# A change to a kernel

A Trainium2 kernel in raw Bass. Each change is traced through the code before it is run; then its result is given, and at the end why.

## The inputs

From the reference program:

~~~python
kernel_name = 'mk_adj_preln_d2_adj_r2_643c5d'
_drawn_inputs = setup_inputs
def setup_inputs(seed: int=0):
    np.random.seed(seed)
    _w = jnp.asarray
    def _rec_inputs():
        import jax
        import jax.numpy as jnp
        _gk = jax.random.key(seed)
        x = -0.000929 + 1 * jax.random.normal(jax.random.fold_in(_gk, 1), (4096, 128), jnp.float32)
        _w = (1.0 + jnp.arange(4096, dtype=jnp.float32)) ** (-0.5)
        _w = _w / _w.mean()
        _pij = jnp.clip(0.00195312 * _w[:, None] * _w[None, :], 0.0, 1.0)
        _a = jax.random.uniform(jax.random.fold_in(_gk, 2), (4096, 4096)) < _pij
        _a = jnp.logical_or(_a, jnp.eye(4096, dtype=bool))
        _af = _a.astype(jnp.float32)
        _af = _af * jax.random.uniform(jax.random.fold_in(_gk, 3), (4096, 4096), jnp.float32, 0.05, 1)
        adj = _af
        return (x, adj)
    x, adj = _rec_inputs()
    def _L0_gnn_setup():
        import jax, jax.numpy as jnp
        import numpy as np
        N, E, D = (4096, 4096, 128)
        key = jax.random.key(seed)
        k1, k2 = jax.random.split(key)
        X = jax.random.normal(k1, (N, D), dtype=jnp.float32)
        H = jax.random.uniform(k2, (N, E), dtype=jnp.float32)
        return {'X': X, 'H': H}
    _L0_gnn_all = _L0_gnn_setup()
    _L0_gnn_in = {k: v for k, v in _L0_gnn_all.items() if k in ()}
    del _L0_gnn_all
    def _L1_gnn_setup():
        import jax, jax.numpy as jnp
        import numpy as np
        N = 8192
        U = 128
        AVG_DEGREE = 32
        key = jax.random.key(seed)
        kx, ka, kw = jax.random.split(key, 3)
        x = jax.random.normal(kx, (N, U), dtype=jnp.float32)
        adj = (jax.random.uniform(ka, (N, N)) < AVG_DEGREE / N).astype(jnp.float32)
        W = jax.random.normal(kw, (U, U), dtype=jnp.float32) * 0.05
        b = jnp.zeros((U,), dtype=jnp.float32)
        return {'x': x, 'adj': adj, 'W': W, 'b': b}
    _L1_gnn_all = _L1_gnn_setup()
    _L1_gnn_in = {k: v for k, v in _L1_gnn_all.items() if k in ('W', 'b')}
    del _L1_gnn_all
    return {'x': x, 'adj': adj, 'L1_gnn_W': _L1_gnn_in['W'], 'L1_gnn_b': _L1_gnn_in['b']}
def setup_inputs(seed=0):
    import zlib
    import numpy as np
    out = dict(_drawn_inputs(seed))
    spreads = {'L1_gnn_b': (0.0, 0.1)}
    factors = {}
    for name, (base, spread) in spreads.items():
        noise = np.random.default_rng([zlib.crc32(name.encode()), seed]).standard_normal(out[name].shape)
        drawn = base * np.exp(spread * noise) if base else spread * noise
        out[name] = jnp.asarray(drawn.astype(out[name].dtype))
    for name, factor in factors.items():
        out[name] = (out[name] * factor).astype(out[name].dtype)
    return out
~~~

## The kernel

This version passes the check below.

~~~python
import concourse.bass as bass
from concourse import mybir
from contextlib import ExitStack
P = 128
N = 4096
NT = N // P
EPS = 1e-5
FLT_MAX = 3.4028234663852886e38
QUARTERS = 4
QC = N // QUARTERS
PAIRS = NT // 2
RAW1 = 5
RISE = 14
RING1 = 5
HEAD = ((0, 4), (4, 16), (16, 32))
WHOLE1 = (0, 1, 4, 7, 10, 13, 15)
WHOLE1_LAST = (0, 1, 4, 7, 10, 12, 13, 14, 15)
WHOLE1_FIRST = (0, 1, 2, 3, 4, 5, 7, 10, 13, 15)
LATE_ROWS = (2, 3, 5)
SPLIT_ROWS = (6, 8, 9, 11, 12, 14) + LATE_ROWS
NODES_AT = (3, 6, 9, 12)
SB = 32
BC = QC // (P // SB)
GROUP = 512
GB = GROUP // SB
GROUPS = N // GROUP
UC = 2
QU = 4
QT = QU * UC
WHOLE3 = (0, 3, 6, 9, 12, 15)
SPLIT3 = tuple(j for j in range(QUARTERS * QU) if j not in WHOLE3)
RAW3 = 4
TURN = 5
RING3 = 3
ORDER = (0, 1, 2, 3, 4, 5, 6, 7, 7, 6, 0, 1, 2, 3, 4, 5)
FIRST = ((0, 0), (0, 1), (0, 2), (1, 0), (1, 1), (1, 2), (0, 3), (1, 3))
PIECES = FIRST + tuple((n, q) for n in range(2, 2 * GROUPS) for q in range(QUARTERS))
SWEEP2 = GROUPS * QUARTERS
UNITS3 = QU * len(PIECES)
EARLY3 = (60, 61, 62, 63)
AHEAD3 = (1, 2)
PIECE0_SP, PIECE0_ACT = (53, 55), (53, 56)
KEPT = range(SWEEP2, SWEEP2 + RAW3)
STORE_AT = (47, 55, 63)
SP_BLOCKS, ACT_BLOCKS = (0, 1), (2, 3)
def build(nc, x_in, adj, w_in, b_in, out):
    f32, f32r = mybir.dt.float32, mybir.dt.float32r
    ALU, ACT = mybir.AluOpType, mybir.ActivationFunctionType
    x_tiles = x_in.rearrange("(t p) d -> p t d", p=P)
    adj_tiles = adj.rearrange("(t p) c -> p t c", p=P)
    adj_blocks = adj.rearrange("(t p) c -> p t c", p=SB)
    nodes = "(q b m c) d -> q b c m d"
    x_nodes = x_in.rearrange(nodes, q=QUARTERS, b=P // SB, m=QT, c=SB)
    out_nodes = out.rearrange(nodes, q=QUARTERS, b=P // SB, m=QT, c=SB)
    ctx = ExitStack()
    with ctx:
        def sb(name, shape, dt=f32, into=ctx):
            return into.enter_context(nc.sbuf_tensor(name, shape, dt))
        def ps(name, shape):
            return ctx.enter_context(nc.psum_tensor(name, shape, f32))
        def sem(name):
            return ctx.enter_context(nc.semaphore(name))
        x = sb("x", [P, NT, P])
        ident = sb("ident", [P, P])
        w = sb("w", [P, P])
        bias = sb("bias", [P, P])
        ones = sb("ones", [P, 2])
        consts = sb("consts", [P, 3])
        f2_hi = sb("f2_hi", [P, UC * len(SPLIT3), P], f32r)
        f2_lo = sb("f2_lo", [P, UC * len(SPLIT3), P], f32r)
        f2_w = sb("f2_w", [P, UC * len(WHOLE3), P])
        stats = sb("stats", [P, 16, 6])
        mv = sb("mv", [P, NT, 2])
        norm = sb("norm", [P, 4, NT])
        deg, inv_deg = sb("deg", [P, QT]), sb("inv_deg", [P, QT])
        sweep1, sweep2 = ExitStack(), ExitStack()
        a_hi = sb("a_hi", [P, RING1, QC], f32r, into=sweep1)
        a_lo = sb("a_lo", [P, RING1, QC], f32r, into=sweep1)
        h_hi = sb("h_hi", [P, 2 * len(SPLIT_ROWS), P], f32r, into=sweep1)
        h_lo = sb("h_lo", [P, 2 * len(SPLIT_ROWS), P], f32r, into=sweep1)
        raw1 = sb("raw1", [P, RAW1, 2, QC], into=sweep1)
        h = sb("h", [P, NT, P], into=sweep1)
        msgT = sb("msgT", [P, QC], into=sweep1)
        degs = sb("degs", [P, QC], into=sweep1)
        u = sb("u", [P, QT, P], into=sweep1)
        sweep1.close()
        raw3 = {n: sb(f"raw3_{n}", [P, GB, BC], into=sweep2) for n in (1, 2)}
        at_hi = sb("at_hi", [P, RING3, UC, GROUP], f32r, into=sweep2)
        at_lo = sb("at_lo", [P, RING3, UC, GROUP], f32r, into=sweep2)
        spare = sb("spare", [P, 512], into=sweep2)
        raw3[3] = sb("raw3_3", [P, GB, BC], into=sweep2)
        f3_hi = sb("f3_hi", [P, UC * len(SPLIT3), P], f32r, into=sweep2)
        f3_lo = sb("f3_lo", [P, UC * len(SPLIT3), P], f32r, into=sweep2)
        f3_w = sb("f3_w", [P, UC * len(WHOLE3), P], into=sweep2)
        nT = sb("nT", [P, 2, QC], into=sweep2)
        zs = sb("zs", [P, 2, QT, P], into=sweep2)
        gap = sb("gap", [P, 5 * 512], into=sweep2)
        raw3[0] = sb("raw3_0", [P, GB, BC], into=sweep2)
        turned = sb("turned", [P, TURN, UC, GROUP], into=sweep2)
        sweep2.close()
        m_ps = ps("m_ps", [P, QC])
        dg = ps("dg", [P, 2, QC])
        tp = ps("tp", [P, 2, 512])
        x_loaded = [sem(f"x_loaded{b}") for b in range(len(HEAD))]
        nodes_loaded = [sem(f"nodes_loaded{q}") for q in range(QUARTERS)]
        w_loaded, b_loaded = sem("w_loaded"), sem("b_loaded")
        consts_set, consts_ready = sem("consts_set"), sem("consts_ready")
        raw1_loaded = [sem(f"raw1_loaded{n}") for n in range(RAW1)]
        mv_ready = sem("mv_ready")
        norm_ready = sem("norm_ready")
        h_ready = sem("h_ready")
        h_lo_ready = sem("h_lo_ready")
        late_rounded = sem("late_rounded")
        hi1_done, lo1_done = sem("hi1_done"), sem("lo1_done")
        deg_added = sem("deg_added")
        degs_ready = sem("degs_ready")
        main1_done, rest1_done = sem("main1_done"), sem("rest1_done")
        half_done = sem("half_done")
        msgT_copied = sem("msgT_copied")
        msg_turned = sem("msg_turned")
        inv_ready = sem("inv_ready")
        u_ready = sem("u_ready")
        relu_done = sem("relu_done")
        h2_ready = sem("h2_ready")
        dve_step, act_step, pool_step = sem("dve_step"), sem("act_step"), sem("pool_step")
        raw3_loaded = [sem(f"raw3_loaded{n}") for n in range(RAW3)]
        t3_done = sem("t3_done")
        hi3_done, lo3_done = sem("hi3_done"), sem("lo3_done")
        main3_done, rest3_done = sem("main3_done"), sem("rest3_done")
        n_copied = sem("n_copied")
        xw_done = sem("xw_done")
        z_ready = sem("z_ready")
        x1_split, x1_ready = sem("x1_split"), sem("x1_ready")
        silu_done = sem("silu_done")
        y_ready = sem("y_ready")
        y_out = [sem("y_out0"), sem("y_out1")]
        block = ctx.enter_context(nc.Block())
        def whole1(v):
            return v % PAIRS in {0: WHOLE1_FIRST, QUARTERS - 1: WHOLE1_LAST}.get(v // PAIRS, WHOLE1)
        splits1 = [v for v in range(QUARTERS * PAIRS) if not whole1(v)]
        def split1(v):
            return splits1.index(v)
        def split_before(v):
            return sum(s < v for s in splits1)
        def whole3(unit):
            return PIECES[unit // QU][1] * QU + unit % QU in WHOLE3
        splits3 = [unit for unit in range(UNITS3) if not whole3(unit)]
        def split3(unit):
            return splits3.index(unit)
        def last_unit(n):
            return max(QU * i + QU - 1 for i in range(len(PIECES)) if PIECES[i][0] == n)
        def first_unit(n):
            return min(QU * i for i in range(len(PIECES)) if PIECES[i][0] == n)
        def piece_loads(i):
            return i // RAW3 + (1 if i < SWEEP2 else 0)
        def pair_of(n):
            return n // 2
        def group_after(unit, later):
            ends = [n for n in range(2 * GROUPS) if last_unit(n) == unit - later]
            return ends[0] if ends else None
        def compact(tiles, kind):
            return UC * kind.index(tiles // UC) + tiles % UC
        def split_tiles(q):
            return sum(UC for j in SPLIT3 if j < q * QU)
        def turned_free(eng, unit):
            back = unit - TURN
            if back >= 0:
                if whole3(back):
                    eng.wait_ge(main3_done, back + 1)
                else:
                    eng.wait_ge(lo3_done, split3(back) + 1)
        def raw3_free(eng, i):
            if i in (1, 2):
                eng.wait_ge(main1_done, splits1[-1] + 1)
                eng.wait_ge(lo1_done, 2 * len(splits1))
                eng.wait_ge(rest1_done, len(splits1))
            elif i == 3:
                eng.wait_ge(main1_done, QUARTERS * PAIRS - 2)
                eng.wait_ge(deg_added, QUARTERS * PAIRS - 2)
            elif i >= RAW3:
                eng.wait_ge(t3_done, QU * (i - RAW3 + 1))
        def load3(eng, i, blocks):
            n, q = PIECES[i]
            rows = slice(ORDER[n] * GB, (ORDER[n] + 1) * GB)
            raw3_free(eng, i)
            for b in blocks:
                eng.dma_start(raw3[i % RAW3][b * SB:(b + 1) * SB],
                              adj_blocks[:, rows, q * QC + b * BC:q * QC + (b + 1) * BC])\
                   .then_inc(raw3_loaded[i % RAW3], 16)
        def parts(r):
            return (0, 1) if r == GROUPS - 1 else (0,)
        def tiles(r, part):
            n = QT // len(parts(r))
            return slice(part * n, (part + 1) * n)
        def store(eng, r, part, blocks):
            q, m = ORDER[2 * r] // 2, tiles(r, part)
            eng.wait_ge(y_ready, r - QUARTERS + part + 1)
            for b in blocks:
                eng.dma_start(out_nodes[q, b][:, m], zs[b * SB:(b + 1) * SB, r % 2, m]).then_inc(y_out[r % 2], 16)
        def turned_nodes(dst, half=None):
            blocks = slice(0, P // SB) if half is None else slice(2 * half, 2 * half + 2)
            return dst.rearrange("p (m b c) -> p b m c", b=P // SB, c=SB)[:, blocks]
        def natural(src):
            return src.rearrange("p (b m c) -> p b m c", m=QT, c=SB)
        @block.sync
        def _(sp):
            def load1(v):
                q, k = v // PAIRS, v % PAIRS
                if v >= RAW1:
                    back = v - RAW1
                    sp.wait_ge(deg_added, back + 1)
                    if whole1(back):
                        sp.wait_ge(main1_done, back + 1)
                    else:
                        sp.wait_ge(lo1_done, 2 * split1(back) + 2)
                sp.dma_start(raw1[:, v % RAW1], adj_tiles[:, 2 * k:2 * k + 2, q * QC:(q + 1) * QC])\
                  .then_inc(raw1_loaded[v % RAW1], 16)
            for b, (lo, hi) in enumerate(HEAD):
                sp.dma_start(h[:, lo:hi], x_tiles[:, lo:hi]).then_inc(x_loaded[b], 16)
                load1(b)
            for v in range(len(HEAD), QUARTERS * PAIRS):
                load1(v)
                if v in PIECE0_SP:
                    load3(sp, 0, SP_BLOCKS[PIECE0_SP.index(v):][:1])
                if v % PAIRS in NODES_AT:
                    q, b = v // PAIRS, NODES_AT.index(v % PAIRS)
                    sp.dma_start(x[b * SB:(b + 1) * SB, q * QT:(q + 1) * QT], x_nodes[q, b])\
                      .then_inc(nodes_loaded[q], 16)
            for i in range(1, len(PIECES)):
                if i not in KEPT:
                    load3(sp, i, SP_BLOCKS)
                if i in STORE_AT:
                    store(sp, GROUPS // 2 + STORE_AT.index(i), 0, range(P // SB))
            for part in parts(GROUPS - 1):
                store(sp, GROUPS - 1, part, SP_BLOCKS)
            for r in (0, 1):
                sp.wait_ge(y_out[r], 16 * (P // SB) * sum(len(parts(n)) for n in range(QUARTERS + r, GROUPS, 2)))
        @block.tensor
        def _(pe):
            def main1(v, half):
                q, k = v // PAIRS, v % PAIRS
                cols = slice(half * 512, (half + 1) * 512)
                acc = m_ps[:, cols]
                if half == 0:
                    pe.wait_ge(raw1_loaded[v % RAW1], 16 * (v // RAW1 + 1))
                    if whole1(v):
                        pe.wait_ge(h_ready, 2 * k + 2)
                    else:
                        pe.wait_ge(h_lo_ready, SPLIT_ROWS.index(k) + 1)
                if k == 0 and q > 0:
                    pe.wait_ge(msgT_copied, 2 * (q - 1) + half + 1)
                for i in range(2):
                    first = k == 0 and i == 0
                    if whole1(v):
                        last = k == PAIRS - 1 and i == 1 and whole1(v - 1)
                        mm = pe.matmul(acc, h[:, 2 * k + i], raw1[:, v % RAW1, i, cols], start=first, stop=last)
                    else:
                        r, s = 2 * SPLIT_ROWS.index(k) + i, 2 * split1(v) + i
                        if half == 0:
                            pe.wait_ge(hi1_done, s + 1)
                        pe.matmul(acc, h_hi[:, r], a_hi[:, s % RING1, cols], start=first, stop=False)
                        mm = pe.matmul(acc, h_lo[:, r], a_hi[:, s % RING1, cols], start=False, stop=False)
                if half == 1:
                    mm.then_inc(main1_done, 1)
                elif k == PAIRS - 1 and whole1(v - 1):
                    mm.then_inc(half_done, 1)
            def rest1(v, half):
                k = v % PAIRS
                cols = slice(half * 512, (half + 1) * 512)
                for i in range(2):
                    r, s = 2 * SPLIT_ROWS.index(k) + i, 2 * split1(v) + i
                    if half == 0:
                        pe.wait_ge(lo1_done, s + 1)
                    mm = pe.matmul(m_ps[:, cols], h_hi[:, r], a_lo[:, s % RING1, cols], start=False,
                                   stop=k == PAIRS - 2 and i == 1)
                if half == 0 and k == PAIRS - 2:
                    mm.then_inc(half_done, 1)
                if half == 1:
                    mm.then_inc(rest1_done, 1)
            def pair1(v):
                before = v % PAIRS > 0 and not whole1(v - 1)
                if v % PAIRS == PAIRS - 1:
                    for half in range(2):
                        main1(v, half)
                        if before:
                            rest1(v - 1, half)
                else:
                    main1(v, 0)
                    main1(v, 1)
                    if before:
                        rest1(v - 1, 0)
                        rest1(v - 1, 1)
            def turn_message(q, part):
                if part == 0:
                    pe.wait_ge(degs_ready, q + 1)
                    pe.wait_ge(u_ready, 2 * q)
                    for m in range(QT):
                        mm = pe.matmul(tp[:, 1, m:m + 1], degs[:, m * P:(m + 1) * P],
                                       ones[:, 0:1], start=True, stop=True)
                    mm.then_inc(msg_turned, 1)
                    pe.wait_ge(msgT_copied, 2 * q + 2)
                else:
                    pe.wait_ge(inv_ready, q + 1)
                for m in range(QT // 2):
                    t = part * (QT // 2) + m
                    mm = pe.transpose(tp[:, part, m * P:(m + 1) * P], msgT[:, t * P:(t + 1) * P], ident[:, :])
                mm.then_inc(msg_turned, 1)
            def main3(unit):
                n, q = PIECES[unit // QU]
                j = q * QU + unit % QU
                f_hi, f_lo, f_w = (f2_hi, f2_lo, f2_w) if n < GROUPS else (f3_hi, f3_lo, f3_w)
                acc = dg[:, 0, (n % 2) * 512:(n % 2 + 1) * 512]
                first = unit == first_unit(n)
                if first and n < 2:
                    pe.wait_ge(degs_ready, QUARTERS)
                elif first:
                    pe.wait_ge(n_copied, n - 1)
                if n == 0 and unit % QU == 0:
                    pe.wait_ge(h2_ready, q + 1)
                if n == GROUPS and unit % QU == 0:
                    pe.wait_ge(x1_ready, q + 1)
                if whole3(unit):
                    pe.wait_ge(t3_done, unit + 1)
                    for c in range(UC):
                        mm = pe.matmul(acc, f_w[:, UC * WHOLE3.index(j) + c], turned[:, unit % TURN, c],
                                       start=first and c == 0, stop=False)
                else:
                    s, r = split3(unit) % RING3, UC * SPLIT3.index(j)
                    pe.wait_ge(hi3_done, split3(unit) + 1)
                    for c in range(UC):
                        pe.matmul(acc, f_hi[:, r + c], at_hi[:, s, c], start=first and c == 0, stop=False)
                        mm = pe.matmul(acc, f_lo[:, r + c], at_hi[:, s, c], start=False, stop=False)
                mm.then_inc(main3_done, 1)
            def rest3(unit):
                n, q = PIECES[unit // QU]
                s, r = split3(unit) % RING3, UC * SPLIT3.index(q * QU + unit % QU)
                f_hi = f2_hi if n < GROUPS else f3_hi
                pe.wait_ge(lo3_done, split3(unit) + 1)
                for c in range(UC):
                    mm = pe.matmul(dg[:, 0, (n % 2) * 512:(n % 2 + 1) * 512], f_hi[:, r + c], at_lo[:, s, c],
                                   start=False, stop=unit + 1 == last_unit(n) and c == UC - 1)
                mm.then_inc(rest3_done, 1)
            def xw(r):
                pe.wait_ge(n_copied, 2 * r + 2)
                pe.wait_ge(z_ready, r)
                for part in parts(r):
                    for m in range(QT)[tiles(r, part)]:
                        mm = pe.matmul(m_ps[:, m * P:(m + 1) * P], nT[:, r % 2, m * P:(m + 1) * P], w[:, :],
                                       start=True, stop=True)
                    mm.then_inc(xw_done, 1)
            pe.wait_ge(consts_ready, 1)
            for _ in range(RISE):
                pe.matmul(tp[:, 0, 0:P], ident[:, :], ident[:, :], start=True, stop=True)
            for v in range(QUARTERS * PAIRS):
                pair1(v)
                if v >= PAIRS and v % PAIRS == 2:
                    turn_message(v // PAIRS - 1, 0)
                if v >= PAIRS and v % PAIRS == 9:
                    turn_message(v // PAIRS - 1, 1)
            pe.wait_ge(w_loaded, 16)
            for unit in range(UNITS3):
                main3(unit)
                if unit > 0 and not whole3(unit - 1):
                    rest3(unit - 1)
                if unit == 1:
                    turn_message(QUARTERS - 1, 0)
                if unit == 7:
                    turn_message(QUARTERS - 1, 1)
                ended = group_after(unit, 4)
                if ended is not None and ended % 2 == 1:
                    xw(pair_of(ended))
            xw(GROUPS - 1)
        @block.scalar
        def _(act):
            act.dma_start(w[:, :], w_in).then_inc(w_loaded, 16)
            act.dma_start(bias[:, :], b_in.rearrange("(a d) -> a d", a=1).to_broadcast([P, P])).then_inc(b_loaded, 16)
            def relu(dst, src, t):
                return act.activation(dst, src, ACT.Relu, bias=norm[:, 3, t:t + 1], scale=norm[:, 2, t:t + 1])
            def norm_rows(k):
                for b in range(len(HEAD)):
                    if HEAD[b][0] == 2 * k:
                        act.wait_ge(norm_ready, b + 1)
                for t in (2 * k, 2 * k + 1):
                    if k in splits1:
                        relu(h_hi[:, 2 * SPLIT_ROWS.index(k) + t % 2], h[:, t], t)
                    relu(h[:, t], h[:, t], t).then_inc(h_ready, 1)
            def round_late(k):
                r = 2 * SPLIT_ROWS.index(k)
                act.wait_ge(h_ready, 2 * k + 2)
                act.activation(h_hi[:, r:r + 2], h[:, 2 * k:2 * k + 2], ACT.Copy).then_inc(late_rounded, 1)
            def hi1(v):
                act.wait_ge(raw1_loaded[v % RAW1], 16 * (v // RAW1 + 1))
                for i in range(2):
                    s = 2 * split1(v) + i
                    if s >= RING1:
                        act.wait_ge(main1_done, splits1[(s - RING1) // 2] + 1)
                        act.wait_ge(lo1_done, s - RING1 + 1)
                    act.activation(a_hi[:, s % RING1], raw1[:, v % RAW1, i], ACT.Copy).then_inc(hi1_done, 1)
            def copy_message(q):
                act.wait_ge(msg_turned, 3 * q)
                act.wait_ge(half_done, q + 1)
                act.activation(turned_nodes(msgT[:, :], 0), natural(m_ps[:, 0:512]), ACT.Copy).then_inc(msgT_copied, 1)
                act.wait_ge(main1_done, (q + 1) * PAIRS)
                act.wait_ge(rest1_done, split_before((q + 1) * PAIRS))
                act.activation(turned_nodes(msgT[:, :], 1), natural(m_ps[:, 512:1024]), ACT.Copy).then_inc(msgT_copied, 1)
            def relu2(q):
                act.wait_ge(norm_ready, len(HEAD) + q + 1)
                act.wait_ge(h2_ready, q)
                for m in range(QT):
                    t = q * QT + m
                    if t // UC in SPLIT3:
                        relu(f2_hi[:, compact(t, SPLIT3)], x[:, t], t)
                        ins = relu(u[:, compact(t, SPLIT3) - split_tiles(q)], x[:, t], t)
                    else:
                        ins = relu(f2_w[:, compact(t, WHOLE3)], x[:, t], t)
                ins.then_inc(relu_done, 1)
            def hi3(unit):
                s = split3(unit)
                act.wait_ge(t3_done, unit + 1)
                if s == 0:
                    act.wait_ge(main1_done, splits1[-1] + 1)
                    act.wait_ge(rest1_done, len(splits1))
                if s >= RING3:
                    act.wait_ge(main3_done, splits3[s - RING3] + 1)
                    act.wait_ge(lo3_done, s - RING3 + 1)
                act.activation(at_hi[:, s % RING3], turned[:, unit % TURN], ACT.Copy).then_inc(hi3_done, 1)
            def copy_n(n):
                r = pair_of(n)
                act.wait_ge(main3_done, last_unit(n) + 1)
                act.wait_ge(rest3_done, split3(last_unit(n) - 1) + 1)
                act.wait_ge(xw_done, r - 1) if r >= 2 else None
                half = ORDER[n] % 2
                act.activation(turned_nodes(nT[:, r % 2], half),
                               natural(dg[:, 0, (n % 2) * 512:(n % 2 + 1) * 512]), ACT.Copy).then_inc(n_copied, 1)
            def silu(r, part=0):
                z = zs[:, r % 2, tiles(r, part)]
                act.wait_ge(z_ready, r + part + 1)
                act.activation(z, z, ACT.Silu).then_inc(silu_done, 1)
            def x1_hi(r):
                act.wait_ge(silu_done, r + 1)
                for mm in range(QU):
                    j, tiles = r * QU + mm, slice(UC * mm, UC * mm + UC)
                    dst = f3_w if j in WHOLE3 else f3_hi
                    at = UC * (WHOLE3 if j in WHOLE3 else SPLIT3).index(j)
                    ins = act.activation(dst[:, at:at + UC], zs[:, r % 2, tiles], ACT.Copy)
                ins.then_inc(x1_split, 1)
            normed = 0
            for v in splits1:
                while normed < PAIRS and normed < v + 3:
                    norm_rows(normed)
                    normed += 1
                if v == splits1[split_before(PAIRS)]:
                    for late in LATE_ROWS:
                        round_late(late)
                if v >= PAIRS and v == splits1[split_before(v // PAIRS * PAIRS)]:
                    copy_message(v // PAIRS - 1)
                hi1(v)
                if v >= 2 * PAIRS and v == splits1[split_before(v // PAIRS * PAIRS)]:
                    relu2(v // PAIRS - 2)
                if v in PIECE0_ACT:
                    load3(act, 0, ACT_BLOCKS[PIECE0_ACT.index(v):][:1])
            load3(act, 1, ACT_BLOCKS)
            load3(act, 2, ACT_BLOCKS)
            for unit in AHEAD3:
                hi3(unit)
            relu2(QUARTERS - 2)
            copy_message(QUARTERS - 1)
            for unit in range(UNITS3):
                if not whole3(unit) and unit not in AHEAD3:
                    hi3(unit)
                i = unit // QU + RAW3 - 1
                if unit == 1:
                    load3(act, 3, ACT_BLOCKS)
                if unit % QU == 0 and RAW3 <= i < len(PIECES) and i not in KEPT:
                    load3(act, i, ACT_BLOCKS)
                if unit == 17:
                    relu2(QUARTERS - 1)
                ended = group_after(unit, 4)
                if ended is not None:
                    copy_n(ended)
                ended = group_after(unit, 9)
                if ended is not None and ended % 2 == 1:
                    silu(pair_of(ended))
                    if ended < GROUPS:
                        x1_hi(pair_of(ended))
            copy_n(2 * GROUPS - 1)
            for part in parts(GROUPS - 1):
                silu(GROUPS - 1, part)
            for part in parts(GROUPS - 1):
                store(act, GROUPS - 1, part, ACT_BLOCKS)
        @block.vector
        def _(dve):
            count = [0]
            def step(ins):
                count[0] += 1
                ins.then_inc(dve_step, 1)
                dve.wait_ge(dve_step, count[0])
            def statistics(src, tiles, ready):
                dve.wait_ge(mv_ready, ready)
                for n, t in enumerate(tiles):
                    ins = dve.bn_stats(stats[:, n, :], src[:, t])
                step(ins)
                for n, t in enumerate(tiles):
                    ins = dve.bn_aggr(mv[:, t, :], stats[:, n, :])
                return ins
            def head(b):
                dve.wait_ge(x_loaded[b], 16)
                statistics(h, range(*HEAD[b]), b).then_inc(mv_ready, 1)
            def add_degrees(v):
                src = raw1[:, v % RAW1]
                dve.wait_ge(raw1_loaded[v % RAW1], 16 * (v // RAW1 + 1))
                if v % PAIRS == 0:
                    if v > 0:
                        dve.wait_ge(degs_ready, v // PAIRS)
                    dve.tensor_copy(dg[:, :, :], src).then_inc(deg_added, 1)
                else:
                    dve.wait_ge(deg_added, v)
                    dve.tensor_tensor(dg[:, :, :], src, dg[:, :, :], ALU.add).then_inc(deg_added, 1)
            def sum_degrees(q):
                dve.wait_ge(deg_added, (q + 1) * PAIRS)
                dve.wait_ge(msg_turned, 3 * q)
                total = turned_nodes(degs[:, :])
                step(dve.tensor_copy(total, natural(dg[:, 0, :])))
                dve.tensor_tensor(total, natural(dg[:, 1, :]), total, ALU.add).then_inc(degs_ready, 1)
            def invert(q):
                total, inv, finite = (tp[:, 1, n * QT:(n + 1) * QT] for n in range(3))
                clamped = deg[:, :]
                dve.wait_ge(msg_turned, 3 * q + 1)
                step(dve.reciprocal(inv, total))
                step(dve.tensor_scalar(clamped, inv, -FLT_MAX, FLT_MAX, ALU.max, ALU.min))
                step(dve.tensor_tensor(finite, inv, clamped, ALU.is_equal))
                dve.tensor_tensor(inv_deg[:, :], clamped, finite, ALU.mult).then_inc(inv_ready, 1)
            def add_message(q, part):
                dve.wait_ge(msg_turned, 3 * q + 2 + part)
                dve.wait_ge(inv_ready, q + 1)
                if part == 0:
                    dve.wait_ge(nodes_loaded[q], 16 * (P // SB))
                for m in range(QT // 2):
                    k = part * (QT // 2) + m
                    row = x[:, q * QT + k, :]
                    ins = dve.scalar_tensor_tensor(out=row, in0=tp[:, part, m * P:(m + 1) * P],
                                                   scalar=inv_deg[:, k:k + 1], in1=row, op0=ALU.mult, op1=ALU.add)
                ins.then_inc(u_ready, 1)
            def node_statistics(q, part):
                dve.wait_ge(u_ready, 2 * q + part + 1)
                k = q * QT + part * (QT // 2)
                ins = statistics(x, range(k, k + QT // 2), len(HEAD) + q)
                if part == 1:
                    ins.then_inc(mv_ready, 1)
            def turn3(unit):
                i, m = unit // QU, unit % QU * UC
                if unit % QU == 0:
                    dve.wait_ge(raw3_loaded[i % RAW3], 16 * (P // SB) * piece_loads(i))
                turned_free(dve, unit)
                src = raw3[i % RAW3][:, :, m * SB:(m + UC) * SB].rearrange("p t (m c) -> p m t c", c=SB)
                dst = turned[:, unit % TURN].rearrange("p m (t r) -> p m t r", r=SB)
                dve.transpose(dst, src).then_inc(t3_done, 1)
            def add_bias(r, part=0):
                m = tiles(r, part)
                dve.wait_ge(xw_done, r + part + 1)
                if r == 0:
                    dve.wait_ge(b_loaded, 16)
                if 2 <= r < QUARTERS + 2:
                    dve.wait_ge(x1_ready, r - 1)
                elif r >= QUARTERS + 2:
                    dve.wait_ge(y_out[r % 2], 16 * (P // SB))
                dve.tensor_tensor(zs[:, r % 2, m], m_ps[:, :].rearrange("p (t d) -> p t d", d=P)[:, m],
                                  bias[:, :].rearrange("p (a d) -> p a d", a=1)
                                  .to_broadcast([P, QT // len(parts(r)), P]), ALU.add).then_inc(z_ready, 1)
            def residual(r, part=0):
                q, m = ORDER[2 * r] // 2, tiles(r, part)
                y = zs[:, r % 2, m]
                dve.wait_ge(silu_done, r + part + 1)
                dve.tensor_tensor(y, y, x[:, q * QT:(q + 1) * QT][:, m], ALU.add).then_inc(y_ready, 1)
            head(0)
            head(1)
            for v in range(QUARTERS * PAIRS):
                add_degrees(v)
                if v == 0:
                    head(2)
                q, k = v // PAIRS - 1, v % PAIRS
                if q >= 0:
                    if k == 7:
                        invert(q)
                    if k == 8:
                        add_message(q, 0)
                    if k == 9:
                        node_statistics(q, 0)
                    if k == 12:
                        add_message(q, 1)
                    if k == 13:
                        node_statistics(q, 1)
                if k == PAIRS - 1:
                    sum_degrees(q + 1)
                if v in EARLY3:
                    turn3(EARLY3.index(v))
            last = QUARTERS - 1
            for unit in range(len(EARLY3), UNITS3):
                turn3(unit)
                if unit == 7:
                    invert(last)
                if unit == 8:
                    add_message(last, 0)
                if unit == 9:
                    node_statistics(last, 0)
                if unit == 12:
                    add_message(last, 1)
                if unit == 13:
                    node_statistics(last, 1)
                ended = group_after(unit, 9)
                if ended is not None and ended % 2 == 1:
                    add_bias(pair_of(ended))
                ended = group_after(unit, 14)
                if ended is not None and ended % 2 == 1 and ended >= GROUPS:
                    residual(pair_of(ended))
            for part in parts(GROUPS - 1):
                add_bias(GROUPS - 1, part)
            for part in parts(GROUPS - 1):
                residual(GROUPS - 1, part)
        @block.gpsimd
        def _(pool):
            for n, value in enumerate((EPS, -1.0, -0.5)):
                pool.memset(consts[:, n:n + 1], value)
            pool.memset(ones[:, :], 1.0)
            pool.memset(ident[:, :], 0.0).then_inc(consts_set, 1)
            pool.wait_ge(consts_set, 1)
            pool.affine_select(out=ident[:, :], in_=ident[:, :], compare_op=ALU.not_equal, fill=1.0,
                               base=0, pattern=[[-1, P]], channel_multiplier=1).then_inc(consts_ready, 1)
            def scale_shift(lo, hi, n):
                eps, minus, power = (consts[:, m:m + 1].to_broadcast([P, hi - lo]) for m in range(3))
                pool.wait_ge(mv_ready, n + 1)
                pool.tensor_tensor(norm[:, 0, lo:hi], mv[:, lo:hi, 1], eps, ALU.add)
                pool.tensor_tensor(norm[:, 1, lo:hi], mv[:, lo:hi, 0], minus, ALU.mult).then_inc(pool_step, 1)
                pool.wait_ge(pool_step, 2 * n + 1)
                pool.tensor_tensor(norm[:, 2, lo:hi], norm[:, 0, lo:hi], power, ALU.pow).then_inc(pool_step, 1)
                pool.wait_ge(pool_step, 2 * n + 2)
                pool.tensor_tensor(norm[:, 3, lo:hi], norm[:, 1, lo:hi], norm[:, 2, lo:hi], ALU.mult)\
                    .then_inc(norm_ready, 1)
            def lo_h(k):
                r = 2 * SPLIT_ROWS.index(k)
                pool.wait_ge(h_ready, 2 * k + 2)
                if k in LATE_ROWS:
                    pool.wait_ge(late_rounded, LATE_ROWS.index(k) + 1)
                pool.tensor_tensor(h_lo[:, r:r + 2], h[:, 2 * k:2 * k + 2], h_hi[:, r:r + 2].bitcast(f32),
                                   ALU.subtract).then_inc(h_lo_ready, 1)
            def lo1(v):
                for i in range(2):
                    s = 2 * split1(v) + i
                    pool.wait_ge(hi1_done, s + 1)
                    if s >= RING1:
                        pool.wait_ge(rest1_done, (s - RING1) // 2 + 1)
                    pool.tensor_tensor(a_lo[:, s % RING1], raw1[:, v % RAW1, i], a_hi[:, s % RING1].bitcast(f32),
                                       ALU.subtract).then_inc(lo1_done, 1)
            def lo_h2(q):
                tiles = slice(split_tiles(q), split_tiles(q + 1))
                pool.wait_ge(relu_done, q + 1)
                pool.tensor_tensor(f2_lo[:, tiles], u[:, 0:split_tiles(q + 1) - split_tiles(q)],
                                   f2_hi[:, tiles].bitcast(f32), ALU.subtract).then_inc(h2_ready, 1)
            def lo3(unit):
                s = split3(unit)
                pool.wait_ge(hi3_done, s + 1)
                if s >= RING3:
                    pool.wait_ge(rest3_done, s - RING3 + 1)
                pool.tensor_tensor(at_lo[:, s % RING3], turned[:, unit % TURN], at_hi[:, s % RING3].bitcast(f32),
                                   ALU.subtract).then_inc(lo3_done, 1)
            def lo_x1(r):
                pool.wait_ge(x1_split, r + 1)
                split = [mm for mm in range(QU) if r * QU + mm in SPLIT3]
                for mm in split:
                    at = UC * SPLIT3.index(r * QU + mm)
                    ins = pool.tensor_tensor(f3_lo[:, at:at + UC], zs[:, r % 2, UC * mm:UC * mm + UC],
                                             f3_hi[:, at:at + UC].bitcast(f32), ALU.subtract)
                ins.then_inc(x1_ready, 1)
            for b, (lo, hi) in enumerate(HEAD):
                scale_shift(lo, hi, b)
            for v in splits1:
                q, k = v // PAIRS, v % PAIRS
                if q == 0:
                    lo_h(k)
                if v == splits1[split_before(PAIRS)]:
                    for late in LATE_ROWS:
                        lo_h(late)
                lo1(v)
                if q >= 1 and k == 14:
                    scale_shift((q - 1) * QT, q * QT, len(HEAD) + q - 1)
                if q >= 2 and k == 3:
                    lo_h2(q - 2)
            scale_shift((QUARTERS - 2) * QT, (QUARTERS - 1) * QT, len(HEAD) + QUARTERS - 2)
            for unit in AHEAD3:
                lo3(unit)
            lo_h2(QUARTERS - 2)
            for unit in range(UNITS3):
                if not whole3(unit) and unit not in AHEAD3:
                    lo3(unit)
                if unit == 15:
                    scale_shift((QUARTERS - 1) * QT, NT, len(HEAD) + QUARTERS - 1)
                if unit == 18:
                    lo_h2(QUARTERS - 1)
                ended = group_after(unit, 10)
                if ended is not None and ended % 2 == 1 and ended < GROUPS:
                    lo_x1(pair_of(ended))
_INS = ["x", "adj", "L1_gnn_W", "L1_gnn_b"]
def kernel(**inputs):
    import numpy as _np
    import concourse.bacc as _bacc
    from concourse import mybir as _mybir
    from concourse.bass_utils import run_bass_kernel_spmd as _run
    nc = _bacc.Bacc("TRN2", target_bir_lowering=False, num_devices=1)
    arrays, args = {}, []
    for name in _INS:
        a = _np.ascontiguousarray(inputs[name])
        arrays[f"in_{name}_dram"] = a
        args.append(nc.dram_tensor(f"in_{name}_dram", a.shape, _mybir.dt.from_np(a.dtype), kind="ExternalInput").ap())
    args.append(nc.dram_tensor("out_dram", (N, P), _mybir.dt.float32, kind="ExternalOutput").ap())
    build(nc, *args)
    r = _run(nc, [arrays], core_ids=[0])
    return r.results[0]["out_dram"]
~~~

## The check

Each version is built for the chip and then run in the instruction-level simulator with its race detector on. The run must end, and the outputs must be finite and agree with the reference within bounds. A version can fail by a data race, a semaphore race, a deadlock, NaN or inf, wrong values, a read of memory that it has not written, or a refusal by the build. The simulator fills memory that was never written with NaN and refuses most reads of bytes that still belong to an earlier tile.

## Change 1, to the kernel above

~~~diff
--- before.py
+++ after.py
@@ -27,11 +27,13 @@
 UC = 2
 QU = 4
 QT = QU * UC
-WHOLE3 = (0, 3, 6, 9, 12, 15)
+WHOLE3 = (0, 5, 10, 15)
+DVE_EVEN, DVE_ODD = (3, 13), (3, 8, 13)
+DVE_LAG = 3
 SPLIT3 = tuple(j for j in range(QUARTERS * QU) if j not in WHOLE3)
 RAW3 = 4
 TURN = 5
-RING3 = 3
+RING3 = 4
 ORDER = (0, 1, 2, 3, 4, 5, 6, 7, 7, 6, 0, 1, 2, 3, 4, 5)
 FIRST = ((0, 0), (0, 1), (0, 2), (1, 0), (1, 1), (1, 2), (0, 3), (1, 3))
 PIECES = FIRST + tuple((n, q) for n in range(2, 2 * GROUPS) for q in range(QUARTERS))
@@ -62,8 +64,6 @@
             return ctx.enter_context(nc.semaphore(name))
         x = sb("x", [P, NT, P])
         ident = sb("ident", [P, P])
-        w = sb("w", [P, P])
-        bias = sb("bias", [P, P])
         ones = sb("ones", [P, 2])
         consts = sb("consts", [P, 3])
         f2_hi = sb("f2_hi", [P, UC * len(SPLIT3), P], f32r)
@@ -87,14 +87,15 @@
         raw3 = {n: sb(f"raw3_{n}", [P, GB, BC], into=sweep2) for n in (1, 2)}
         at_hi = sb("at_hi", [P, RING3, UC, GROUP], f32r, into=sweep2)
         at_lo = sb("at_lo", [P, RING3, UC, GROUP], f32r, into=sweep2)
-        spare = sb("spare", [P, 512], into=sweep2)
-        raw3[3] = sb("raw3_3", [P, GB, BC], into=sweep2)
         f3_hi = sb("f3_hi", [P, UC * len(SPLIT3), P], f32r, into=sweep2)
         f3_lo = sb("f3_lo", [P, UC * len(SPLIT3), P], f32r, into=sweep2)
+        w = sb("w", [P, P], into=sweep2)
+        bias = sb("bias", [P, P], into=sweep2)
+        spare = sb("spare", [P, 256], into=sweep2)
+        raw3[3] = sb("raw3_3", [P, GB, BC], into=sweep2)
         f3_w = sb("f3_w", [P, UC * len(WHOLE3), P], into=sweep2)
         nT = sb("nT", [P, 2, QC], into=sweep2)
         zs = sb("zs", [P, 2, QT, P], into=sweep2)
-        gap = sb("gap", [P, 5 * 512], into=sweep2)
         raw3[0] = sb("raw3_0", [P, GB, BC], into=sweep2)
         turned = sb("turned", [P, TURN, UC, GROUP], into=sweep2)
         sweep2.close()
@@ -125,7 +126,8 @@
         dve_step, act_step, pool_step = sem("dve_step"), sem("act_step"), sem("pool_step")
         raw3_loaded = [sem(f"raw3_loaded{n}") for n in range(RAW3)]
         t3_done = sem("t3_done")
-        hi3_done, lo3_done = sem("hi3_done"), sem("lo3_done")
+        hi3_done = sem("hi3_done")
+        lo3_pool, lo3_dve = sem("lo3_pool"), sem("lo3_dve")
         main3_done, rest3_done = sem("main3_done"), sem("rest3_done")
         n_copied = sem("n_copied")
         xw_done = sem("xw_done")
@@ -147,6 +149,26 @@
         splits3 = [unit for unit in range(UNITS3) if not whole3(unit)]
         def split3(unit):
             return splits3.index(unit)
+        def by_dve(unit):
+            n, q = PIECES[unit // QU]
+            return q * QU + unit % QU in (DVE_ODD if n % 2 else DVE_EVEN)
+        def wait_lo3(eng, unit):
+            mine = [s for s in splits3 if by_dve(s) == by_dve(unit)]
+            eng.wait_ge(lo3_dve if by_dve(unit) else lo3_pool, mine.index(unit) + 1)
+        def lo3(eng, unit):
+            s = split3(unit)
+            eng.wait_ge(hi3_done, s + 1)
+            if s == RING3 - 1:
+                eng.wait_ge(main1_done, QUARTERS * PAIRS - 3)
+                eng.wait_ge(deg_added, QUARTERS * PAIRS - 3)
+            if s >= RING3:
+                eng.wait_ge(rest3_done, s - RING3 + 1)
+            return eng.tensor_tensor(at_lo[:, s % RING3], turned_tile(unit), at_hi[:, s % RING3].bitcast(f32),
+                                     ALU.subtract)
+        def turned_tile(unit):
+            if by_dve(unit):
+                return dg[:, 1, :].rearrange("p (m r) -> p m r", m=UC)
+            return turned[:, unit % TURN]
         def last_unit(n):
             return max(QU * i + QU - 1 for i in range(len(PIECES)) if PIECES[i][0] == n)
         def first_unit(n):
@@ -164,19 +186,25 @@
             return sum(UC for j in SPLIT3 if j < q * QU)
         def turned_free(eng, unit):
             back = unit - TURN
-            if back >= 0:
+            if by_dve(unit):
+                earlier = [s for s in splits3 if by_dve(s) and s < unit]
+                if earlier:
+                    wait_lo3(eng, earlier[-1])
+                else:
+                    eng.wait_ge(degs_ready, QUARTERS)
+            elif back >= 0:
                 if whole3(back):
                     eng.wait_ge(main3_done, back + 1)
                 else:
-                    eng.wait_ge(lo3_done, split3(back) + 1)
+                    wait_lo3(eng, back)
         def raw3_free(eng, i):
             if i in (1, 2):
                 eng.wait_ge(main1_done, splits1[-1] + 1)
                 eng.wait_ge(lo1_done, 2 * len(splits1))
                 eng.wait_ge(rest1_done, len(splits1))
             elif i == 3:
-                eng.wait_ge(main1_done, QUARTERS * PAIRS - 2)
-                eng.wait_ge(deg_added, QUARTERS * PAIRS - 2)
+                eng.wait_ge(main1_done, QUARTERS * PAIRS - 4)
+                eng.wait_ge(deg_added, QUARTERS * PAIRS - 4)
             elif i >= RAW3:
                 eng.wait_ge(t3_done, QU * (i - RAW3 + 1))
         def load3(eng, i, blocks):
@@ -335,7 +363,7 @@
                 n, q = PIECES[unit // QU]
                 s, r = split3(unit) % RING3, UC * SPLIT3.index(q * QU + unit % QU)
                 f_hi = f2_hi if n < GROUPS else f3_hi
-                pe.wait_ge(lo3_done, split3(unit) + 1)
+                wait_lo3(pe, unit)
                 for c in range(UC):
                     mm = pe.matmul(dg[:, 0, (n % 2) * 512:(n % 2 + 1) * 512], f_hi[:, r + c], at_lo[:, s, c],
                                    start=False, stop=unit + 1 == last_unit(n) and c == UC - 1)
@@ -343,6 +371,8 @@
             def xw(r):
                 pe.wait_ge(n_copied, 2 * r + 2)
                 pe.wait_ge(z_ready, r)
+                if r == 0:
+                    pe.wait_ge(w_loaded, 16)
                 for part in parts(r):
                     for m in range(QT)[tiles(r, part)]:
                         mm = pe.matmul(m_ps[:, m * P:(m + 1) * P], nT[:, r % 2, m * P:(m + 1) * P], w[:, :],
@@ -357,7 +387,6 @@
                     turn_message(v // PAIRS - 1, 0)
                 if v >= PAIRS and v % PAIRS == 9:
                     turn_message(v // PAIRS - 1, 1)
-            pe.wait_ge(w_loaded, 16)
             for unit in range(UNITS3):
                 main3(unit)
                 if unit > 0 and not whole3(unit - 1):
@@ -372,8 +401,6 @@
             xw(GROUPS - 1)
         @block.scalar
         def _(act):
-            act.dma_start(w[:, :], w_in).then_inc(w_loaded, 16)
-            act.dma_start(bias[:, :], b_in.rearrange("(a d) -> a d", a=1).to_broadcast([P, P])).then_inc(b_loaded, 16)
             def relu(dst, src, t):
                 return act.activation(dst, src, ACT.Relu, bias=norm[:, 3, t:t + 1], scale=norm[:, 2, t:t + 1])
             def norm_rows(k):
@@ -422,8 +449,8 @@
                     act.wait_ge(rest1_done, len(splits1))
                 if s >= RING3:
                     act.wait_ge(main3_done, splits3[s - RING3] + 1)
-                    act.wait_ge(lo3_done, s - RING3 + 1)
-                act.activation(at_hi[:, s % RING3], turned[:, unit % TURN], ACT.Copy).then_inc(hi3_done, 1)
+                    wait_lo3(act, splits3[s - RING3])
+                act.activation(at_hi[:, s % RING3], turned_tile(unit), ACT.Copy).then_inc(hi3_done, 1)
             def copy_n(n):
                 r = pair_of(n)
                 act.wait_ge(main3_done, last_unit(n) + 1)
@@ -473,6 +500,10 @@
                     load3(act, 3, ACT_BLOCKS)
                 if unit % QU == 0 and RAW3 <= i < len(PIECES) and i not in KEPT:
                     load3(act, i, ACT_BLOCKS)
+                if unit == 7:
+                    act.dma_start(w[:, :], w_in).then_inc(w_loaded, 16)
+                    act.dma_start(bias[:, :], b_in.rearrange("(a d) -> a d", a=1).to_broadcast([P, P]))\
+                       .then_inc(b_loaded, 16)
                 if unit == 17:
                     relu2(QUARTERS - 1)
                 ended = group_after(unit, 4)
@@ -553,7 +584,7 @@
                     dve.wait_ge(raw3_loaded[i % RAW3], 16 * (P // SB) * piece_loads(i))
                 turned_free(dve, unit)
                 src = raw3[i % RAW3][:, :, m * SB:(m + UC) * SB].rearrange("p t (m c) -> p m t c", c=SB)
-                dst = turned[:, unit % TURN].rearrange("p m (t r) -> p m t r", r=SB)
+                dst = turned_tile(unit).rearrange("p m (t r) -> p m t r", r=SB)
                 dve.transpose(dst, src).then_inc(t3_done, 1)
             def add_bias(r, part=0):
                 m = tiles(r, part)
@@ -607,12 +638,17 @@
                     add_message(last, 1)
                 if unit == 13:
                     node_statistics(last, 1)
+                if by_dve(unit - DVE_LAG):
+                    lo3(dve, unit - DVE_LAG).then_inc(lo3_dve, 1)
                 ended = group_after(unit, 9)
                 if ended is not None and ended % 2 == 1:
                     add_bias(pair_of(ended))
                 ended = group_after(unit, 14)
                 if ended is not None and ended % 2 == 1 and ended >= GROUPS:
                     residual(pair_of(ended))
+            for unit in range(UNITS3 - DVE_LAG, UNITS3):
+                if by_dve(unit):
+                    lo3(dve, unit).then_inc(lo3_dve, 1)
             for part in parts(GROUPS - 1):
                 add_bias(GROUPS - 1, part)
             for part in parts(GROUPS - 1):
@@ -656,13 +692,6 @@
                 pool.wait_ge(relu_done, q + 1)
                 pool.tensor_tensor(f2_lo[:, tiles], u[:, 0:split_tiles(q + 1) - split_tiles(q)],
                                    f2_hi[:, tiles].bitcast(f32), ALU.subtract).then_inc(h2_ready, 1)
-            def lo3(unit):
-                s = split3(unit)
-                pool.wait_ge(hi3_done, s + 1)
-                if s >= RING3:
-                    pool.wait_ge(rest3_done, s - RING3 + 1)
-                pool.tensor_tensor(at_lo[:, s % RING3], turned[:, unit % TURN], at_hi[:, s % RING3].bitcast(f32),
-                                   ALU.subtract).then_inc(lo3_done, 1)
             def lo_x1(r):
                 pool.wait_ge(x1_split, r + 1)
                 split = [mm for mm in range(QU) if r * QU + mm in SPLIT3]
@@ -687,11 +716,11 @@
                     lo_h2(q - 2)
             scale_shift((QUARTERS - 2) * QT, (QUARTERS - 1) * QT, len(HEAD) + QUARTERS - 2)
             for unit in AHEAD3:
-                lo3(unit)
+                lo3(pool, unit).then_inc(lo3_pool, 1)
             lo_h2(QUARTERS - 2)
             for unit in range(UNITS3):
-                if not whole3(unit) and unit not in AHEAD3:
-                    lo3(unit)
+                if not whole3(unit) and not by_dve(unit) and unit not in AHEAD3:
+                    lo3(pool, unit).then_inc(lo3_pool, 1)
                 if unit == 15:
                     scale_shift((QUARTERS - 1) * QT, NT, len(HEAD) + QUARTERS - 1)
                 if unit == 18:
~~~

### Trace

1. The hunks, in order.
 - Constants: `WHOLE3` is now (0,5,10,15), `SPLIT3` has 12 entries, `RING3` is 4, and `DVE_EVEN`, `DVE_ODD`, `DVE_LAG` are new.
 - SBUF: `w` and `bias` move into sweep2; `spare` shrinks, `gap` goes, `raw3_3` moves.
 - Semaphores: `lo3_done` becomes `lo3_pool` and `lo3_dve`.
 - Helpers: `by_dve`, `wait_lo3`, shared `lo3`, and `turned_tile`, which puts DVE units in `dg[:, 1]`.
 - `turned_free` gets a DVE branch; the `raw3_free` threshold for i=3 goes from 62 to 60.
 - `rest3`, `xw` and `hi3`: new waits and source.
 - The `w`/`bias` DMAs move to ACT unit 7.
 - `turn3` uses `turned_tile`; the DVE loop and its tail issue `lo3`; Pool skips DVE units.

2. SBUF space in bytes.
 - Base: x 16384, ident 512, ones 8, consts 12, f2_hi and f2_lo 12288 each, f2_w 4096, stats 384, mv 256, norm 512, deg and inv_deg 64. Sum 46804.
 - sweep2: raw3_1 and raw3_2 32768, at_hi and at_lo 32768, f3_hi and f3_lo 24576, w and bias 1024, spare 1024, raw3_3 16384, f3_w 4096, nT 8192, zs 8192, raw3_0 16384, turned 20480. Sum 165888.
 - Total 212692. The Trainium skill's SBUF page gives about 208 KiB usable, 212992. The margin is at most 300 bytes, or 256 if small tensors pad to 32. It fits, but any builder reserve is not printed.

3. Overlays, as offsets from sweep2's start.
 - sweep1: a_hi 0, a_lo 20480, h_hi 40960, h_lo 50176, raw1 59392 (slots of 8192), h 100352, msgT 116736, degs 120832, u 124928, end 129024.
 - sweep2: at_hi 32768, at_lo 49152, f3_hi 65536, f3_lo 77824, w 90112, bias 90624, spare 91136, raw3_3 92160, f3_w 108544, nT 112640, zs 120832, raw3_0 129024.
 - So raw3_0 and turned are still clear of sweep1, but nT slot 1 now lies on msgT, zs slot 0 on degs and zs slot 1 on u.

4. Can nT or zs overwrite live data?
 - nT slot 1 is first written by `copy_n(2)`, which waits `main3_done` ≥ 48. The last msgT read is `turn_message(3, 1)` at PE unit 7, and the skill's TensorE page says matmuls complete in program order. Ordered.
 - degs is last read at PE unit 1; `add_bias(0)` waits `xw_done` 1, later on PE. Ordered.
 - u is last read by `lo_h2(3)`, which raises `h2_ready` to 4. PE takes that at n=0, q=3, long before the xw(1) that `add_bias(1)` needs. Ordered. u also holds enough: each quarter has 3 split pairs, 6 tiles of 8.

5. Is raw3_3 loaded too early with the threshold 60? It covers raw1 slot 4 (last v=59) and h tiles 0..15. v=59 is split, so `main1_done` 60 alone does not show that Pool's `lo1(59)` has read raw1. Both issuers, however, have already passed load3 for i=1, with `eng.wait_ge(lo1_done, 2 * len(splits1))`. `deg_added` ≥ 60 covers v=59, and the last whole pair with k≤7 is v=55. Closed.

6. at_lo slot 2 spans 57344..61440, so it touches raw1 slot 0 (v=60), yet the extra wait fires only at `s == RING3 - 1`. Is s=2 exposed?
 - Splits are units 1,2,3,4,6..., so s=2 is unit 3, a DVE unit. Its `lo3` waits `hi3_done` ≥ 3.
 - ACT runs only units 1 and 2 ahead; `hi3(3)` comes after `copy_message(3)`, which waits `main1_done` ≥ 64. PE is finished with slot 0.
 - DVE's own add was counted by `sum_degrees(3)`, and turn3(3) waits `degs_ready` 4.
 - Slots 0 and 1 lie on h_hi and h_lo; `hi3` at s=0 waits for main1 and rest1 through v=59, the last split. Closed.

7. w and bias lie in raw1 slot 3, whose last user is v=63. At ACT unit 7, `copy_message(3)` has taken `main1_done` 64. `hi3(7)` waits `t3_done` ≥ 8; turn3(3) came after `degs_ready` 4, which came after `deg_added` 64. Both readers are finished. `xw(0)` waits `w_loaded` 16 and add_bias(0) still waits `b_loaded` 16, so there is no unwritten read.

8. The new PSUM tile.
 - m_ps takes 2 banks, dg 4 and tp 2: all 8. `dg[:, 1]` is two banks apart from main3's accumulators.
 - The DVE transpose writes fp32, 4-byte as the skill's PSUM page requires. ACT may read PSUM; DVE's `lo3` has one PSUM input and one SBUF input. Pool never gets a DVE unit.
 - Chain: turn3 → `t3_done` → hi3 on ACT → `hi3_done` → `lo3` on DVE → `lo3_dve` → next DVE turn3. DVE write, ACT read and DVE read never overlap. Unit 3's turn waits `degs_ready` 4, after the degree sum has read these banks.

9. Is each `lo3` issued before the next DVE turn waits on it? DVE units are 3, 15, 20, 25, 29, 35, 45, 51, 56, 61, 67... The smallest gap is 4 (25 to 29), and the lag is 3: lo3(25) is issued in loop trip 28. Unit 3 is handled in trip 6, before turn3(8) needs it. The last is 253, issued in the tail range(253, 256). Counts match.

10. The turned ring skips a slot for a DVE unit, so turn3(unit+5) waits on `lo3_dve`, not on the true last user, unit−5 or older. For j=3 the last user is j=14 of the previous group, split index s−3; `rest3_done` ≥ s−3 reaches only index s−4.
 The direct wait therefore does not cover it. But turn3(unit+3) has back = unit−2, j=1, a Pool unit, and `lo3_pool` is a running count from one engine that includes j=14. For j=13 in an even group, the wait for j=11 covers j=8. For unit 30, whose slot last held unit 10, earlier waits are far past it. For unit 34, turn3(33) waits on 28, after 24. Closed by the intermediate waits.

11. at_hi and at_lo with four slots. `hi3` waits main3 and `wait_lo3` of s−4; `lo3` waits `rest3_done` ≥ s−3, meaning index s−4 is finished. Pool and DVE write a shared slot only across that wait, and rest3 waits on the owning engine's count. Each semaphore has one incrementing engine.

12. Deadlock.
 - Early: DVE trip 6 needs hi3(3), which needs copy_message(3) and relu2(2); both rest on DVE work from the v loop. PE unit 7 needs `inv_ready` from DVE trip 7, which needs `msg_turned` from PE unit 1. Forward.
 - Middle: lo3(15) in trip 18 needs hi3(15), before ACT's relu2 at unit 17; `rest3_done` ≥ 8 needs PE only through unit 10. PE's rest3(15) follows main3(16), already turned.
 - Group end at L: lo3(L+4) in trip L+7 needs hi3(L+4), which ACT issues before copy_n; add_bias comes in trip L+9. lo3(L+9) comes in trip L+12 and needs only hi3, issued before silu. No cycle.

13. Arithmetic: j=0 is whole and starts each bank; j=14 is split and 15 whole, so `stop=unit + 1 == last_unit(n)` still falls on the last matmul, rest3(14). The DVE units' lo values are the same subtraction as Pool's, on another engine.

14. Nothing found fails. The riskiest new access is DVE's reuse of `dg[:, 1]`, closed by `wait_lo3(eng, earlier[-1])` and `eng.wait_ge(degs_ready, QUARTERS)`. The remaining doubt is the small SBUF margin. The forecast is a pass.

Verdict before the run: it passes the check (chance of passing: 83 in 100).

### Result

The version passed the check.

## Why change 1 passed

A near version deadlocked:

~~~text
DeadlockException: Deadlock detected!
simulate(): machine quiescent with 21 timeline(s) still parked — deadlock:
  Core 0: PE is stuck at I-3134 (Matmult, kernel.py:368): lo3_dve (Sem144) is 39 and must be >= 40. Everything found on this core that adds to it has run; DVE I-5716 (TensorTensor, kernel.py:166) is the last in program order.
  Core 0: PL is stuck at I-6491 (EventSemaphore, just after kernel.py:166): barrier_Pool_Activation_PE_DVE_SP_gather (Sem96) is 0 and must be >= 4. ACT I-6482 (Drain, just after kernel.py:227) would add 1, but comes 9 instructions after I-4542, where ACT is stuck; 3 more instructions would add to it.
[cut]
~~~

From that version to this one:

~~~diff
--- before.py
+++ after.py
@@ -647,4 +647,7 @@
                 if ended is not None and ended % 2 == 1 and ended >= GROUPS:
                     residual(pair_of(ended))
+            for unit in range(UNITS3 - DVE_LAG, UNITS3):
+                if by_dve(unit):
+                    lo3(dve, unit).then_inc(lo3_dve, 1)
             for part in parts(GROUPS - 1):
                 add_bias(GROUPS - 1, part)
~~~

The change splits one counter into `lo3_pool` and `lo3_dve`, and the DVE issues its subtractions three trips late: `if by_dve(unit - DVE_LAG):`. The loop ends at trip 255 (`UNITS3` is 256), so it reaches unit 252 at most. With `DVE_ODD` holding 13, the last group's DVE units are 243, 248 and 253; unit 253 would need trip 256. The added tail `for unit in range(UNITS3 - DVE_LAG, UNITS3):` covers 253 to 255 and issues it.

The near version lacks that tail. Eight even groups give 2 DVE units each and eight odd groups 3, so 40 increments are owed and 39 are issued. The message says exactly this: `lo3_dve` "is 39 and must be >= 40", and the DVE TensorTensor it names is "the last in program order". The waiting Matmult is, by count, the first of `rest3(253)`, through `wait_lo3(pe, unit)`. ACT is named as stuck at I-4542; that is likely `copy_n(2 * GROUPS - 1)`, which needs `main3_done` at 256. Pool stands at the closing barrier.

The rule comes from the code and is borne out by the message: every count a `wait_lo3` asks for must be issued by its engine.

The trace in hindsight. The forecast was right. Step 9 decided it: "The last is 253, issued in the tail range(253, 256). Counts match." Recounted: 16 plus 24 makes 40 DVE units, smallest gap 4 against a lag of 3.

Step 14 names the `dg[:, 1]` reuse as the riskiest access; the near run shows the tail to be the line that a neighbouring version lost.

One sentence of step 12 is false, without harm to the verdict: `lo3(L+9)` does not need "only hi3", because `lo3` also waits `rest3_done`. Nor does `silu` meet it: `silu` is issued only after an odd group, and there L+9 is j=8 of an even group, a Pool unit. The recounted 212692 bytes, the sweep offsets and the ring cases in step 10 hold. Step 2 left an unprinted builder reserve open; the pass settles that the build accepts the layout. It also settles, for the simulator only, the overlays of steps 4 to 7 and the PSUM sharing of step 8. The near version's behaviour on a chip was not run.

To carry over. When work on one engine is issued a fixed number of loop trips late, list the units in the last trips and check that a tail issues each, comparing total increments with the largest count any wait demands.
